# A change to a kernel

A Trainium2 kernel in raw Bass. Each change is traced through the code before it is run; then its result is given, and at the end why.

## The inputs

The reference program's inputs, by name, type and shape:

~~~text
x: float32 [8, 128, 512]
ctx_4096: float32 [8, 128, 512]
pos_BxS2: int32 [8, 128]
mask_BxSxS2_ik0: int32 [8, 128, 128]
mask_1x1xSxS2_ff0: float32 [1, 1, 128, 128]
mask_SxS2_bk0: bool [128, 128]
g_xattn: float32 [4]
g_ffn: float32 [4]
L0_xattn_Wq: float32 [512, 4096]
L0_xattn_Wk: float32 [512, 1024]
L0_xattn_Wv: float32 [512, 1024]
L0_xattn_Wo: float32 [4096, 512]
L0_ffn_base_W: float32 [512, 512]
L0_ffn_gate_W: float32 [28, 512]
L0_ffn_lora_A: float32 [28, 8, 512]
L0_ffn_lora_B: float32 [28, 512, 8]
L1_xattn_q_proj_w: float32 [4096, 512]
L1_xattn_k_proj_w: float32 [1024, 512]
L1_xattn_v_proj_w: float32 [1024, 512]
L1_xattn_o_proj_w: float32 [512, 4096]
L1_xattn_q_norm_w: float32 [128]
L1_xattn_k_norm_w: float32 [128]
L1_ffn_qweight: int32 [512, 512]
L1_ffn_scales: float32 [8192, 1]
L1_ffn_zeros: float32 [8192, 1]
L1_ffn_bias: float32 [512]
L2_xattn_w_q: float32 [512, 512]
L2_xattn_w_k: float32 [128, 512]
L2_xattn_w_v: float32 [128, 512]
L2_xattn_w_out: float32 [512, 512]
L2_ffn_gate_w: float32 [16, 512]
L2_ffn_w_gate_up: float32 [16, 256, 512]
L2_ffn_w_down: float32 [16, 512, 128]
L2_ffn_shared_w_gate_up: float32 [1024, 512]
L2_ffn_shared_w_down: float32 [512, 512]
L3_xattn_Wq: float32 [4096, 512]
L3_xattn_Wk: float32 [1024, 512]
L3_xattn_Wv: float32 [1024, 512]
L3_xattn_Wo: float32 [512, 4096]
L3_xattn_q_norm_w: float32 [128]
L3_xattn_k_norm_w: float32 [128]
L3_ffn_gate_w: float32 [8, 512]
L3_ffn_gate_b: float32 [8]
L3_ffn_expert_w: float32 [8, 512, 512]
L3_ffn_expert_b: float32 [8, 512]
~~~

## The kernel

This version passes the check below. Parts that the changes do not touch are left out, as marked.

~~~python
from collections import defaultdict
from contextlib import ExitStack
import numpy as np
import concourse.bass as bass
from concourse import mybir
F32 = mybir.dt.float32
F32R = mybir.dt.float32r
I32 = mybir.dt.int32
U8 = mybir.dt.uint8
BF16 = mybir.dt.bfloat16
ALU = mybir.AluOpType
ACT = mybir.ActivationFunctionType
AX = mybir.AxisListType.X
P = 128
NB = 8
T = NB * P
D = 512
CH = D // P
G = 8
R = 4
HG = R * P
# ... lines 22 to 29 left out
E2, SHARED_TILES = 16, 4
E3 = 8
TOP2 = 2
TILES2 = TOP2 * T // P + E2 - 1
TILES3 = T // P + E3 - 1
CLEAR = 512
BATCHES = ((0, 6), (6, NB))
# ... lines 37 to 41 left out
LO_ROW = 32
HL = E0 * RANK
# ... lines 44 to 49 left out
SCALE = float(P) ** -0.5
BLOCK = 32
BLOCKS = P // BLOCK
# ... lines 53 to 58 stand in the diff
        self.sem, self.by, self.made, self.numbers, self.counting = sem, by, 0, {}, True
    def of(self, key):
        return self.sem, self.by * (self.numbers.get(key, 0) if self.counting else self.numbers[key])
    def now(self, key):
        self.made += 1
        if self.counting:
            self.numbers[key] = self.made
        assert self.numbers[key] == self.made, key
        return self.sem, self.by
# ... lines 68 to 73 left out
class Schedule:
# ... lines 75 to 77 left out
        self.plan, self.landing, self.asked = [], [], 0
# ... lines 79 to 81 left out
        self.order = []
        self.first, self.units, self.five, self.tables = {}, {}, {}, {}
# ... lines 84 to 88 left out
    def at(self, i, order, name, *args, needs=(), frees=()):
        self.events[i].append((order, len(self.events[i]), name, args, needs, frees))
    def need(self, rows, i, order, kind="float"):
        numbers = [self.asked + m for m in range(len(rows))]
        self.asked += len(rows)
        self.plan.extend((i, order, n, half, kind, row) for n, row in zip(numbers, rows)
                         for half in range(2 if kind in ("float", "quantised") else 1))
        return numbers
    def norm(self, i, stage, b, late=False):
# ... lines 98 to 109 left out
    def attention(self, layer, first, base):
        lag = 6
        units = [(g, b) for g in range(G) for b in range(NB)]
        self.first[layer], self.units[layer] = first, units
        for u, (g, b) in enumerate(units):
# ... lines 115 to 124 left out
                    needs=[five[2], self.ctx[b]])
            self.at(i, 45 if ahead else 70, "project", layer, u, needs=five[0:2],
# ... lines 127 to 150 stand in the diff
    def small_heads(self, first, base):
        self.first[2] = first
# ... lines 153 to 190 left out
        low = self.need([base], done_at[0] + 1, 72)
# ... lines 192 to 212 left out
        first = done_at[-1] + 3
# ... lines 214 to 264 left out
    def ffn3(self, done_at, _):
# ... lines 266 to 274 left out
        first = done_at[-1] + 2
# ... lines 276 to 282 left out
        for j in range(EXTRA3):
            self.at(first + max(0, j - 2), 12, "fetch_weights3", j)
# ... lines 285 to 291 stand in the diff
            if s % 2 == 0:
                if KINDS[layer] == "plain":
# ... lines 294 to 314 left out
        self.plan.sort(key=lambda x: x[:4])
# ... lines 316 to 343 left out
        item = self.landing[0]
# ... lines 345 to 362 left out
    def run(self):
        one = {*self.ctx.values(), self.routers}
        self.fetch(-1)
        for n, order in enumerate((13, 14, 17, 18, 20, 21, 22)):
# ... lines 367 to 372 left out
            self.at(2 + n, 8, "late_constants", n)
        self.at(3, 71.5, "make_constants")
# ... lines 375 to 381 stand in the diff
                    now, engine = args
# ... lines 383 to 406 left out
def build(nc, io, out, sublayers=8):
    with ExitStack() as ctx:
        def sb(name, shape, dt=F32):
            return ctx.enter_context(nc.sbuf_tensor(name, shape, dt))
        def pb(name, width):
            return ctx.enter_context(nc.psum_tensor(name, [P, width], F32))
        signals = []
        def signal(name, by=1):
            signals.append(Signal(ctx.enter_context(nc.semaphore(name)), by))
            return signals[-1]
        plan = Schedule(sublayers)
        X = sb("X", [P, NB, XW])
        qk = sb("qk", [P, (R + 1) * P])
        sq = sb("sq", [P, (R + 1) * P])
        qT = [sb(f"qT_{k}", [P, HG], F32R) for k in "hl"]
# ... lines 422 to 428 stand in the diff
        pT = [sb(f"pT_{k}", [P, HG], F32R) for k in "hl"]
        oT = [sb(f"oT_{k}", [P, HG], F32R) for k in "hl"]
        tables = sb("tables", [P, NB, P])
        mask13 = sb("mask13", [P, P])
        mask2u = sb("mask2u", [P, P], U8)
# ... lines 434 to 447 stand in the diff
        pw = sb("pw", [P, 8])
# ... lines 449 to 453 left out
        nmx = sb("nmx", [P, 4, R])
# ... lines 455 to 458 left out
        with ExitStack() as until_last_layer:
            def early(name, shape, dt):
                return until_last_layer.enter_context(nc.sbuf_tensor(name, shape, dt))
# ... lines 462 to 469 left out
                mask0 = until_small_heads.enter_context(nc.sbuf_tensor("mask0", [P, NB, P], BF16))
# ... lines 471 to 477 left out
        before, ones = (mid[:, k * P:(k + 1) * P] for k in range(2, 4))
# ... lines 479 to 482 left out
        def f32(ap):
            return ap.bitcast(F32)
        def cols(n, width=P):
            return slice(n * width, (n + 1) * width)
# ... lines 487 to 531 left out
        kbd2 = [ring_slot(slot) for slot, _, _ in plan.lent[0:2]]
# ... lines 533 to 535 left out
        probs2 = [m[:, k, :] for m in (W, S) for k in range(2)]
        slots_x = nc.dram_tensor("slots_x", (E2 * T, XW), F32).ap()
# ... lines 538 to 557 stand in the diff
            signal(n) for n in ("ln_turned", "low", "low_turned", "ffn0", "ffn1", "logits", "gate_up", "down"))
        expanded = signal("expanded")
        ranked, counted, rows_turned, tile_done = (
            signal(n) for n in ("ranked", "counted", "rows_turned", "tile_done"))
        pv2 = signal("pv2")
# ... lines 563 to 569 stand in the diff
        den_summed2 = signal("den_summed2")
        const, stat, normed_x, xnT_lo, dequant, v_lo, summed, normed, roped_v, qT_lo, kT_lo = (
# ... lines 572 to 579 left out
        onehot_made, slot_made, tabled = (signal(n) for n in ("onehot", "slot", "tabled"))
        blocks_made, p_split = signal("blocks"), signal("p_split")
# ... lines 582 to 588 stand in the diff
        cleared, dispatch_in = signal("cleared", 16), signal("dispatch_in", 16)
        y_stored = [signal(f"y_stored{k}", 16) for k in range(2)]
        scattered = [signal(f"scattered{b}", 16) for b in range(4)]
        consts2_in = [signal(f"consts2_in{k}", 16) for k in range(2)]
        rows_in = [signal(f"rows_in{k}", 16) for k in range(4)]
        weight_in = [signal(f"weight_in{k}", 16) for k in range(4)]
        scales_in, cols_in = signal("scales_in", 16), signal("cols_in", 16)
        x_in = [signal(f"x_in{b}", 16) for b in range(NB)]
        small = {n: signal(f"{n}_in", 16) for n in ("ident", "g_xattn", "g_ffn", "pos", "mask0", "mask13", "mask2", "norm_w0",
                                                    "norm_w1", "norm_w2", "norm_w3", "groupmask", "gate_b", "rev", "bias")}
        def unit(layer, u):
            g, b = plan.units[layer][u]
            at = plan.first[layer] + u
            return KINDS[layer], g, b, at % 2, at % VSLOTS
# ... lines 603 to 610 left out
        def per_head(ap):
            return ap.rearrange("p (r k) -> p r k", r=R)
        def blocks_first(ap):
            return ap.rearrange("p (j h q) -> p h j q", j=BLOCKS, q=BLOCK)
        def by_block(ap):
            return ap.rearrange("p (i r q) -> p r i q", i=BLOCKS, q=BLOCK)
        def heads_first(ap):
            return ap.rearrange("p (r i q) -> p r i q", i=BLOCKS, q=BLOCK)
        def turned_keys(ap):
# ... lines 620 to 630 stand in the diff
            n, half, row = item["piece"], item["half"], item["row"]
# ... lines 632 to 680 left out
        def tensor_program(pe):
# ... lines 682 to 727 left out
            def turn_q(layer, u):
                kind, g, b, k, vs = unit(layer, u)
# ... lines 730 to 733 left out
                bank, name = key_bank(layer, u)
                bank_free(name)
# ... lines 736 to 742 stand in the diff
                    pe.matmul(B_s[:, cols(r, 2 * P)], qT[0][:, cols(r)], kT_both[:, :], start=True, stop=False)
                    t = pe.matmul(B_s[:, cols(2 * r)], qT[1][:, cols(r)], kT[0], start=False, stop=True)
                t.then_inc(*scored.now((layer, u)))
                read["sc"] = read["kT"] = sc_read.of((layer, u))
            def turn_p(layer, u):
# ... lines 748 to 1007 left out
        def scalar_program(act):
            v_reader, sq_reader, W_reader, S_reader, qT_reader, oT_reader, pT_reader, spare_reader = {}, [], {}, {}, [], [], [], []
            def copy(dst, src, scale=1.0):
                return act.activation(dst, src, ACT.Copy, scale=scale)
            def load_x(b):
                act.dma_start(X[:, b, 0:D], io["x"][b]).then_inc(*x_in[b].now(0))
            def load_small(name, dst, src):
                act.dma_start(dst, src).then_inc(*small[name].now(0))
            def rows(vec):
                return vec.partition_broadcast(P)
            def prologue():
# ... lines 1019 to 1021 left out
                load_small("mask0", S[:, :, :].rearrange("p s n -> p (s n)").bitcast(I32), io["mask0"])
            def late_constants(part):
# ... lines 1024 to 1030 stand in the diff
                    load_small("mask13", mask13[:, :], io["mask13"])
                else:
# ... lines 1033 to 1048 left out
            def split(i):
                item = plan.items[i]
                if item["kind"] == "quantised":
# ... lines 1052 to 1057 stand in the diff
                copy(halves(item)[0], landing_place(item)).then_inc(*piece_hi.now(i))
            def project(layer, u):
                kind, g, b, k, vs = unit(layer, u)
                act.wait_ge(*qkv.of((layer, u)))
# ... lines 1062 to 1072 left out
            def turn_q(layer, u):
                act.wait_ge(*qk_turned.of((layer, u)))
                for sem, value in qT_reader:
                    act.wait_ge(sem, value)
# ... lines 1077 to 1091 stand in the diff
                    act.wait_ge(*qk_turned.of(b - 1))
                else:
# ... lines 1094 to 1099 stand in the diff
                    act.wait_ge(*ffn1_done.of(NB - 1))
                if b > 1:
                    act.wait_ge(*v_group2.of((b - 2, G - 1)))
                copy(vall2[b % 2][0], B_qkv[:, HG + P:HG + 2 * P]).then_inc(*v_hi.now(b))
# ... lines 1104 to 1125 left out
            def turn_p2(c):
# ... lines 1127 to 1130 left out
                elif c % 2 == 0 and plan.lent[2 + p][1]:
                    by, key = plan.lent[2 + p][1]
# ... lines 1133 to 1135 left out
            def copy_o2(b):
                act.wait_ge(*pv2.of((4 * b + 3, 1)))
                for sem, value in oT_reader:
                    act.wait_ge(sem, value)
                copy(oT[0][:, :], B_oT[:, :]).then_inc(*oT_hi.now(b))
# ... lines 1141 to 1164 stand in the diff
                    W_reader[k] = [p_turned.of((layer, u))]
# ... lines 1166 to 1168 left out
            def turn_p(layer, u):
# ... lines 1170 to 1187 left out
            def low(b, part):
                if part == 0:
# ... lines 1190 to 1192 left out
                    copy(hs[:, b % 2, :], B_pt[:, 0:HL]).then_inc(*low_copied.now(b))
                if part == 5:
                    act.wait_ge(*low_gap.of(b))
# ... lines 1196 to 1201 stand in the diff
                spare_reader[:] = [ffn0_done.of(b)]
            def route2(b):
                act.wait_ge(*logits.of(("ffn2", b)))
# ... lines 1205 to 1266 left out
            def turn3(t):
# ... lines 1268 to 1270 left out
                elif t == 0:
                    act.wait_ge(*logits.of(("ffn3", NB - 1)))
                copy(xT3[t % 4], turn_banks3[t % 2][0][:, :]).then_inc(*rows_hi.now(t))
# ... lines 1274 to 1286 stand in the diff
                if route.made:
                    dve.wait_ge(route.sem, route.made)
            def stepped(ins):
                ins.then_inc(*route.now(route.made))
            def fill_mask0():
                dve.wait_ge(*small["mask0"].of(0))
                dve.tensor_scalar(mask0[:, :, :], S[:, :, :].rearrange("p s (b k) -> p (s b) k", k=P).bitcast(I32), 0.0,
                                  HIDE, ALU.is_equal, ALU.mult).then_inc(*const.now("mask0"))
# ... lines 1295 to 1301 stand in the diff
                dve.tensor_tensor(bias[:, :].rearrange("p (a n) -> p a n", n=P), same, same, ALU.subtract
                                  ).then_inc(*const.now("bias_zero"))
                dve.wait_ge(*small["bias"].of(0))
# ... lines 1305 to 1307 left out
                lo = bias[LO_ROW:LO_ROW + E3 + 1, :]
                sub(lo, biases[LO_ROW:, :], f32(lo)).then_inc(*const.now("bias_lo"))
            def ln_stats(stage, b):
# ... lines 1311 to 1321 left out
            def ln_apply(stage, b):
                _, mean, scale = mean_and_rstd(stage, b)
# ... lines 1324 to 1329 stand in the diff
                if stage == "ffn3":
                    return
# ... lines 1332 to 1335 left out
            def split(i):
# ... lines 1337 to 1350 left out
            def project(layer, u):
# ... lines 1352 to 1366 left out
                elif kind == "rope":
# ... lines 1368 to 1371 left out
                    if u < NB:
                        dve.wait_ge(*rope_in[b].of(0))
                    if u:
                        dve.wait_ge(*roped.of((layer, u - 1)))
# ... lines 1376 to 1382 stand in the diff
                    sub(lo, B_unit[:, HG + P:HG + 2 * P], f32(hi)).then_inc(*v_lo.now((layer, u)))
            def normalise(layer, u):
                kind, g, b, k, vs = unit(layer, u)
# ... lines 1386 to 1392 stand in the diff
                                  unit_bank(layer, u)[0][:, 0:HG + P].rearrange("p (h d) -> p h d", d=P),
                                  rn[:, k, 0:R + 1].unsqueeze(2).to_broadcast([P, R + 1, P]), ALU.mult
                                  ).then_inc(*normed.now((layer, u)))
            def fill_tables():
                dve.wait_ge(*small["mask2"].of(0))
                dve.wait_ge(*small["ident"].of(0))
                dve.tensor_copy(ident_r, ident[:, :])
                dve.tensor_scalar(mask2, mask2u[:, :], -1.0, -HIDE, ALU.add, ALU.mult).then_inc(*mask2_made.now(0))
# ... lines 1401 to 1420 stand in the diff
                dve.tensor_reduce(nmx[:, k, :], S3, AX, ALU.max, negate=True).then_inc(*maxed.now((layer, u)))
# ... lines 1422 to 1425 left out
            def turn_p(layer, u):
                dve.wait_ge(*pT_hi.of((layer, u)))
                sub(pT[1][:, :], B_pt[:, :], f32(pT[0][:, :])).then_inc(*pT_lo.now((layer, u)))
            def blocks_p(layer, u):
# ... lines 1430 to 1538 left out
            def ffn0(b):
                dve.wait_ge(*ffn0_done.of(b))
                add_to_x(b, ffn0_bank(b)[0], gates[:, 4:5], ("ffn0", b))
            def fill_pick():
# ... lines 1543 to 1548 stand in the diff
                add_to_x(b, B_qkv[:, 0:D], gates[:, 5:6], ("ffn1", b))
            def choose2(batch, part):
# ... lines 1551 to 1555 left out
                order = rev[:, 0:E2].unsqueeze(1).to_broadcast([P, n, E2])
# ... lines 1557 to 1601 left out
                dve.tensor_copy(slot2_i[:, :, at], slot2[:, :, at]).then_inc(*slot_made.now(("ffn2", batch)))
# ... lines 1603 to 1666 left out
                dve.tensor_tensor(per_row2[2], other, top, ALU.subtract).then_inc(*route_max.now("ffn2"))
# ... lines 1668 to 1674 left out
                dve.tensor_tensor(per_row2[8], per_row2[7], per_row2[3], ALU.mult).then_inc(*comb_made.now("ffn2"))
# ... lines 1676 to 1822 left out
                dve.tensor_scalar(hi, expert3[1][rows, :], lane3[rows, :], None, ALU.is_equal).then_inc(*tabled.now("hi"))
# ... lines 1824 to 1846 left out
            parts = {"fill_mask0": fill_mask0, "make_constants": make_constants, "copy_qkv2": project2, "turn_q2": turn_q2,
# ... lines 1848 to 1854 stand in the diff
                     "collect2": collect2, "up": up,
# ... lines 1856 to 1860 left out
        def pool_program(pool):
# ... lines 1862 to 1884 left out
            def project(layer, u):
# ... lines 1886 to 1895 left out
                elif kind == "rope":
# ... lines 1897 to 1899 left out
                    pool.wait_ge(*roped_v.of((layer, u)))
# ... lines 1901 to 1919 stand in the diff
                    pool.wait_ge(*small["groupmask"].of(0))
                if b > 1:
                    pool.wait_ge(*scored.of(2 * R * (b - 2) + 2 * R - 1))
                elif plan.lent[b][1]:
                    by, key = plan.lent[b][1]
# ... lines 1925 to 2017 left out
            def fetch_weights3(j):
# ... lines 2019 to 2025 left out
                sem = (*weight_in, rope_in[ROWS3])[j % 5]
# ... lines 2027 to 2029 left out
            def tile3(t):
                pool.wait_ge(*row_out.of(t))
                if t:
                    pool.wait_ge(*rope_in[(t - 1) % ROWS3].of(("out", t - 1)))
                row = rows3[t % ROWS3]
                pool.indirect_dma_start(out=out_rows, in_=row[:, 0:D], in_offset=None,
# ... lines 2036 to 2042 stand in the diff
            for name, args in plan.order:
                if name in parts:
                    parts[name](*args)
        def sync_program(sync):
# ... lines 2047 to 2075 left out
            def store_p(layer, u):
# ... lines 2077 to 2080 left out
                sync.dma_start(between_p[k].rearrange("(p n) -> p n", p=P), S[:, k, :]).then_inc(*p_stored[k].now((layer, u)))
            def load_p(layer, u):
                k = unit(layer, u)[3]
# ... lines 2084 to 2089 stand in the diff
                sync.dma_start(tables[:, :, :], io["groupcols"].partition_broadcast(P)).then_inc(*cols_in.now(0))
            def clear_slots(n):
                sync.dma_start(slots_x[n * CLEAR:(n + 1) * CLEAR, :], io["zero"]).then_inc(*cleared.now(n))
# ... lines 2093 to 2106 left out
            def fill_dispatch3():
                sync.wait_ge(*x_add.of(("ffn2", NB - 1, TOP2 - 1)))
                sync.dma_start(dispatch[:, 0:DISPATCH3], io["dispatch3"]).then_inc(*dispatch_in.now(0))
# ... lines 2110 to 2122 stand in the diff
        norm_order = [args for name, args in plan.order if name == "ln_apply"]
        ln_place = {args: n % 2 for n, args in enumerate(norm_order)}
# ... lines 2125 to 2136 left out
    return w.reshape(CH, P, -1).transpose(1, 0, 2)
def _two(w):
# ... lines 2139 to 2144 stand in the diff
    return full
def _two_rows(w):
# ... lines 2147 to 2158 left out
def _layout(i):
    pieces = _big(i["L0_xattn_Wq"], i["L0_xattn_Wk"], i["L0_xattn_Wv"], i["L0_xattn_Wo"])
    low = np.concatenate([i["L0_ffn_lora_A"].reshape(HL, D).T, i["L0_ffn_gate_W"].T], axis=1)
# ... lines 2162 to 2191 left out
        along(number)], axis=1)
# ... lines 2193 to 2198 left out
    return {
# ... lines 2200 to 2213 left out
        "g_ffn": i["g_ffn"],
        "pos": i["pos_BxS2"].T,
# ... lines 2216 to 2223 stand in the diff
        "ident": np.eye(P, dtype=np.float32),
        "groupmask": (groups[:, None] == np.arange(G)[None, :]).astype(np.float32),
# ... lines 2226 to 2233 left out
    io = {n[3:]: nc.dram_tensor(n, a.shape, mybir.dt.from_np(a.dtype), kind="ExternalInput").ap() for n, a in arrays.items()}
# ... lines 2235 to 2239 left out
~~~

## The check

Each version is built for the chip and then run in the instruction-level simulator with its race detector on. The run must end, and the outputs must be finite and agree with the reference within bounds. A version can fail by a data race, a semaphore race, a deadlock, NaN or inf, wrong values, a read of memory that it has not written, or a refusal by the build. The simulator fills memory that was never written with NaN and refuses most reads of bytes that still belong to an earlier tile.

## Change 1, to the kernel above

~~~diff
--- before.py
+++ after.py
@@ -53,6 +53,8 @@
 KINDS = ("rope", "norm", "plain", "norm")
 ASIDE = (0, 1), (0, 3), (3, 1)
 AHEAD = tuple((0, u) for u in range(1, 5))
+TURNED_BY_DMA = {(layer, u) for layer in (0, 1, 3) for u in range(NB, G * NB - 4)}
+LAST_BY_DMA = G * NB - 5
 TURNED_BY_PE = {*((0, u) for u in range(4)), *((3, u) for u in range(G * NB - 4, G * NB))}
 class Signal:
     def __init__(self, sem, by=1):
@@ -127,24 +129,39 @@
                     frees=[(n, "qkv", (layer, u), i + 0.7) for n in five[0:3]] if last else ())
             if KINDS[layer] == "norm":
                 self.at(i + 1, 6 if layer == 1 and u < NB else 10, "normalise", layer, u)
-            self.at(i + 1, 50, "turn_q", layer, u)
-            self.at(i + 1, 50, "split_k", layer, u)
-            self.at(i + 2, 40, "scores", layer, u)
-            self.at(i + 2, 41, "low_scores", layer, u)
-            self.at(i + 2, 56, "mask", layer, u)
-            self.at(i + 2, 71, "exp", layer, u)
-            self.at(i + 3, 9, "probs", layer, u)
-            if (layer, u) in TURNED_BY_PE:
-                self.at(i + lag - 2, 46 if u == 0 and (layer, 1) in AHEAD else 30, "turn_p", layer, u)
+            if (layer, u) in TURNED_BY_DMA:
+                self.at(i + 1, 10.2 if KINDS[layer] == "norm" else 11, "blocks_q", layer, u)
+                self.at(i + 1, 12, "store_q", layer, u)
+                self.at(i + 1, 72, "load_q", layer, u)
+                self.at(i + 2, 13, "split_k", layer, u)
+                self.at(i + 2, 13.5, "split_q", layer, u)
+                self.at(i + 2, 70.5, "scores", layer, u)
+                self.at(i + 3, 4, "mask", layer, u)
+                self.at(i + 3, 16, "exp", layer, u)
+                self.at(i + 3, 40, "probs", layer, u)
+                self.at(i + 3, 42, "blocks_p", layer, u)
+                self.at(i + 3, 42, "store_p", layer, u)
+                self.at(i + 3, 73, "load_p", layer, u)
+                self.at(i + 4, 45, "split_p", layer, u)
             else:
-                self.at(i + 3, 21, "blocks_p", layer, u)
-                self.at(i + 3, 21, "store_p", layer, u)
-                self.at(i + 3, 62, "load_p", layer, u)
-                self.at(i + lag - 2, 60, "split_p", layer, u)
+                self.at(i + 1, 50, "turn_q", layer, u)
+                self.at(i + 1, 50, "split_k", layer, u)
+                self.at(i + 2, 40, "scores", layer, u)
+                self.at(i + 2, 56, "mask", layer, u)
+                self.at(i + 2, 71, "exp", layer, u)
+                self.at(i + 3, 9, "probs", layer, u)
+                if (layer, u) in TURNED_BY_PE:
+                    self.at(i + lag - 2, 46 if u == 0 and (layer, 1) in AHEAD else 30, "turn_p", layer, u)
+                else:
+                    self.at(i + 3, 21, "blocks_p", layer, u)
+                    self.at(i + 3, 21, "store_p", layer, u)
+                    self.at(i + 3, 62, "load_p", layer, u)
+                    self.at(i + lag - 2, 60, "split_p", layer, u)
             self.at(i + lag - 1, 20, "times_v", layer, u)
             self.at(i + lag, 0, "attn_out", layer, u, needs=five[3:5],
                     frees=[(n, "attn_out", (layer, u), i + lag) for n in five[3:5]] if last else ())
-            self.at(i + lag, 10.5 if KINDS[layer] == "norm" else 0, "add_out", layer, u)
+            self.at(i + lag, 10.5 if KINDS[layer] == "norm" or i + lag - 1 - first in range(NB, LAST_BY_DMA + 1) else 0,
+                    "add_out", layer, u)
             if NB <= u < len(units) - NB:
                 self.steady.add(i)
         return [first + units.index((G - 1, b)) + lag for b in range(NB)]
@@ -285,7 +302,7 @@
         return done_at
     def lay_out(self, sublayers):
         self.ctx = {b: self.need([b], 1 + b, 70.5 if b else 69, "ctx")[0] for b in range(NB)}
-        self.routers = self.need([0], 40, 0, "routers")[0]
+        self.routers = self.need([0], 2 * G * NB + 10, 0, "routers")[0]
         first, row, done_at = 1, 0, [0] * NB
         for s in range(sublayers):
             layer = s // 2
@@ -375,7 +392,7 @@
         self.at(5, 74, "make_gates")
         for i in range(1, end + 1):
             for order in ((71, 90) if i < 7 else (15, 90) if i in self.steady else (5, 24, 46, 90)):
-                self.at(i, order, "next", i + order / 100, "dve" if order in (15, 46) else "pool")
+                self.at(i, order, "next", i + order / 100, "dve" if order == 46 else "pool")
         for i in range(end + 1):
             for _, _, name, args, needs, frees in sorted(self.events[i], key=lambda x: x[:2]):
                 if name == "next":
@@ -422,7 +439,10 @@
         kT_both = sb("kT", [P, 2 * P], F32R)
         kT = [kT_both[:, k * P:(k + 1) * P] for k in range(2)]
         v = [sb(f"v_{k}", [P, VSLOTS, P], F32R) for k in "hl"]
+        with ExitStack() as inner_units:
+            q_in = inner_units.enter_context(nc.sbuf_tensor("q_in", [P, BLOCKS, (R + 1) * BLOCK], F32))
         spare = [sb(f"spare_{k}", [P, 2 * P], F32R) for k in "hl"]
+        routers = [sb(f"routers_{k}", [P, CH * E2], F32R) for k in "hl"]
         hsT = [m[0:HL // 2, :] for m in spare]
         S = sb("S", [P, 2, HG])
         W = sb("W", [P, 2, HG])
@@ -434,14 +454,13 @@
         ident = sb("ident", [P, P])
         xn = sb("xn", [P, 2, XW])
         raw = sb("raw", [P, RAWS, HALF])
-        routers = [sb(f"routers_{k}", [P, CH * E2], F32R) for k in "hl"]
         bias = sb("bias", [P, D], F32R)
         pick1 = spare[1][:, P:2 * P]
         gates = sb("gates", [P, 8])
         comb = sb("comb", [P, NB, E2])
         pos = sb("pos", [P, NB], I32)
-        norm_w = sb("norm_w", [P, 4])
-        wqk = sb("wqk", [P, 2])
+        norm_w = sb("norm_w", [P, 8])
+        wqk = sb("wqk", [P, 4])
         groupmask = sb("groupmask", [P, G])
         gate_b = sb("gate_b", [P, E3])
         rev = sb("rev", [P, E0])
@@ -538,20 +557,27 @@
         out_rows = out.rearrange("b p d -> (b p) d")
         slots_y = nc.dram_tensor("slots_y", (TILES2 * P, D), F32).ap()
         between_p = [nc.dram_tensor(f"between_p{k}", (P * HG,), F32).ap() for k in range(2)]
+        between_q = [nc.dram_tensor(f"between_q{k}", (P * (HG + P),), F32).ap() for k in range(2)]
         scales = [tables[:, :, :].rearrange("p a n -> p (a n)")[:, h * HALF:(h + 1) * HALF] for h in range(2)]
         B_qkv = pb("B_qkv", 1024)
-        B_qT = pb("B_qT", 512)[:, :]
         B_s = pb("B_s", 1024)
         B_sc, B_kT = B_s[:, 0:512], B_s[:, 512:1024]
-        B_more = pb("B_more", 1024)
-        B_pt, B_oT = B_more[:, 0:512], B_more[:, 512:1024]
+        B_three = pb("B_three", 1536)
+        B_qT, B_pt, B_oT = (B_three[:, k * 512:(k + 1) * 512] for k in range(3))
+        B_more, B_other = B_three[:, 512:1536], B_three[:, 0:1024]
         def unit_bank(layer, u):
-            return (B_more, ("pt", "oT")) if (layer, u) in ASIDE else (B_qkv, ("qkv",))
+            if (layer, u) in ASIDE:
+                return B_more, ("pt", "oT")
+            return (B_other, ("qT", "pt")) if u % 2 and NB <= u < G * NB - NB else (B_qkv, ("qkv",))
         B_out = pb("B_out", 512)
         def probs_split(layer, u):
             return (pT_lo if (layer, u) in TURNED_BY_PE else p_split).of((layer, u))
         def key_bank(layer, u):
             return (B_pt[:, 0:P], "pt") if NB <= u < G * NB - 2 else (B_out[:, 0:P], "out")
+        def qk_read(layer, u):
+            return (q_blocks if (layer, u) in TURNED_BY_DMA else qk_turned).of((layer, u))
+        def q_split(layer, u):
+            return (q_low if (layer, u) in TURNED_BY_DMA else qT_lo).of((layer, u))
         qkv, qk_turned, scored, p_turned, pv, attn_out = (
             signal(n) for n in ("qkv", "qk_turned", "scored", "p_turned", "pv", "attn_out"))
         ln_turned, low_done, low_turned, ffn0_done, ffn1_done, logits, gate_up, down_done = (
@@ -563,7 +589,8 @@
         tanhed, xnT_hi, piece_hi, v_hi, qk_copied, squared, qT_hi, kT_hi, exped, pT_hi, oT_hi = (
             signal(n) for n in ("tanhed", "xnT_hi", "piece_hi", "v_hi", "qk_copied", "squared", "qT_hi", "kT_hi", "exped",
                                 "pT_hi", "oT_hi"))
-        rows_hi, low_scored = signal("rows_hi"), signal("low_scored")
+        rows_hi, q_blocks, q_low, low_masked, k_scaled = (signal(n) for n in ("rows_hi", "q_blocks", "q_low", "low_masked", "k_scaled"))
+        q_stored, q_loaded = ([signal(f"{n}{k}", 16) for k in range(2)] for n in ("q_stored", "q_loaded"))
         y_copied = {"act": signal("y_copied_act"), "dve": signal("y_copied_dve")}
         low_copied, gap_exp, route_exp, hsT_hi, tanh2, act_hi = (
             signal(n) for n in ("low_copied", "gap_exp", "route_exp", "hsT_hi", "tanh2", "act_hi"))
@@ -582,7 +609,7 @@
         p_stored, p_loaded = ([signal(f"{n}{k}", 16) for k in range(2)] for n in ("p_stored", "p_loaded"))
         variance, rstd_done, mean_square, rms, roped, probs, pw_made = (
             signal(n) for n in ("variance", "rstd", "mean_square", "rms", "roped", "probs", "pw"))
-        kbd_made2, v_group2, masked = signal("kbd2"), signal("v_group2"), signal("masked")
+        kbd_made2, v_group2 = signal("kbd2"), signal("v_group2")
         piece_lo = {"dve": signal("piece_lo_dve"), "pool": signal("piece_lo_pool")}
         rope_in = [signal(f"rope{b}", 16) for b in range(NB)]
         landed = [signal(f"landed{k}", 16) for k in range(RAWS)]
@@ -620,11 +647,14 @@
             return ap.rearrange("p (a j) -> p j a", j=BLOCKS)
         def block_keys(ap):
             return ap.rearrange("p (j a) -> p j a", j=BLOCKS)
-        def key_columns(layer, u):
-            bank = key_bank(layer, u)[0]
-            return bank if (layer, u) in TURNED_BY_PE else turned_keys(bank)
-        def key_rows(layer, u, ap):
-            return ap if (layer, u) in TURNED_BY_PE else block_keys(ap)
+        def key_weights(layer, u):
+            which = layer - 1 + ((layer, u) in TURNED_BY_DMA)
+            return wqk[:, which:which + 1]
+        queries_in = q_in[:, :, 0:R * BLOCK].rearrange("p i (r q) -> p r i q", q=BLOCK)
+        keys_in = q_in[:, :, cols(R, BLOCK)].rearrange("p i (a j) -> p j i a", j=BLOCKS)
+        q_turns = xn[:, :, :].rearrange("p a n -> p (a n)")[:, 0:HG + P]
+        def keys_by_part(ap):
+            return ap.rearrange("p (j i a) -> p j i a", j=BLOCKS, i=BLOCKS)
         score_parts = B_s[:, :].rearrange("p (r a k) -> p r a k", r=R, a=2)
         out_bank2 = B_qkv[:, 0:D]
         def halves(item):
@@ -736,7 +766,7 @@
                 pe.transpose(bank, qk[:, cols(R)], ident[:, :]).then_inc(*qk_turned.now((layer, u)))
                 read["qT"], read[name] = qT_lo.of((layer, u)), kT_lo.of((layer, u))
             def scores(layer, u):
-                pe.wait_ge(*qT_lo.of((layer, u)))
+                pe.wait_ge(*q_split(layer, u))
                 pe.wait_ge(*kT_lo.of((layer, u)))
                 bank_free("sc", "kT")
                 for r in range(R):
@@ -1024,7 +1054,7 @@
                 if part == 0:
                     load_small("bias", W[0:LO_ROW + E3 + 1, 0, :], io["bias"])
                     for n in range(4):
-                        load_small(f"norm_w{n}", norm_w[:, n:n + 1], io["norm_w"][n])
+                        load_small(f"norm_w{n}", norm_w[:, 2 * n:2 * n + 2], io["norm_w"][n])
                 elif part == 1:
                     load_small("g_xattn", gates[:, 0:4], rows(io["g_xattn"]))
                     load_small("g_ffn", gates[:, 4:8], rows(io["g_ffn"]))
@@ -1052,6 +1082,9 @@
                     act.wait_ge(*dequant.of(("scale", i)))
                 else:
                     act.wait_ge(*landed[item["raws"][0]].of(i))
+                if item["kind"] == "routers":
+                    act.wait_ge(*q_low.of((1, LAST_BY_DMA)))
+                    act.wait_ge(*kT_lo.of((1, LAST_BY_DMA)))
                 if item["half"] == 0 and item["kind"] in ("float", "quantised") and item["freed"]:
                     by, key = item["freed"]
                     act.wait_ge(*freed_by[by].of(key))
@@ -1077,15 +1110,27 @@
                 copy(qT[0][:, :], B_qT).then_inc(*qT_hi.now((layer, u)))
             def split_k(layer, u):
                 kind = KINDS[layer]
-                act.wait_ge(*qk_turned.of((layer, u)))
+                by_dma = (layer, u) in TURNED_BY_DMA
+                act.wait_ge(*(q_loaded[unit(layer, u)[3]] if by_dma else qk_turned).of((layer, u)))
                 for sem, value in qT_reader:
                     act.wait_ge(sem, value)
                 if layer == 3 and u == 0:
                     act.wait_ge(*kbd_made2.of(NB - 1))
-                scale = wqk[:, layer // 2:layer // 2 + 1] if kind == "norm" else 1.0
+                scale = key_weights(layer, u) if kind == "norm" else 1.0
                 if kind == "norm" and u == 0:
                     act.wait_ge(*const.of("wqk"))
-                copy(key_rows(layer, u, kT[0]), key_columns(layer, u), scale).then_inc(*kT_hi.now((layer, u)))
+                if by_dma:
+                    if kind == "norm":
+                        copy(keys_in, keys_in, scale).then_inc(*k_scaled.now((layer, u)))
+                        act.wait_ge(*k_scaled.of((layer, u)))
+                    copy(keys_by_part(kT[0]), keys_in).then_inc(*kT_hi.now((layer, u)))
+                else:
+                    copy(block_keys(kT[0]), turned_keys(key_bank(layer, u)[0]), scale).then_inc(*kT_hi.now((layer, u)))
+            def split_q(layer, u):
+                act.wait_ge(*q_loaded[unit(layer, u)[3]].of((layer, u)))
+                for sem, value in qT_reader:
+                    act.wait_ge(sem, value)
+                copy(heads_first(qT[0][:, :]), queries_in).then_inc(*qT_hi.now((layer, u)))
             def project2(b):
                 act.wait_ge(*qkv.of(b))
                 if b:
@@ -1094,6 +1139,8 @@
                     act.wait_ge(*qk_turned.of((1, len(plan.units[1]) - 1)))
                 copy(qk[:, :], B_qkv[:, 0:HG + P]).then_inc(*qk_copied.now(b))
                 if b == 0:
+                    act.wait_ge(*q_low.of((1, LAST_BY_DMA)))
+                    act.wait_ge(*kT_lo.of((1, LAST_BY_DMA)))
                     for sem, value in spare_reader:
                         act.wait_ge(sem, value)
                 if b == 1:
@@ -1141,24 +1188,16 @@
                 oT_reader[:] = [attn_out.of(b)]
             def scores(layer, u):
                 qT_reader[:] = [scored.of((layer, u))]
-            def low_scores(layer, u):
-                k = unit(layer, u)[3]
-                act.wait_ge(*scored.of((layer, u)))
-                if layer == 0 and u == 0:
-                    act.wait_ge(*const.of("mask0"))
-                if layer == 3 and u < 2:
-                    for t in range(TILES2 - 2, TILES2):
-                        act.wait_ge(*y_stored[t % 2].of((2, t)))
-                elif k in S_reader:
-                    act.wait_ge(*S_reader[k])
-                copy(per_head(S[:, k, :]), score_parts[:, :, 1, :], SCALE).then_inc(*low_scored.now((layer, u)))
             def exp(layer, u):
                 kind, g, b, k, vs = unit(layer, u)
                 act.wait_ge(*maxed.of((layer, u)))
                 for token in W_reader.get(k, ()):
                     act.wait_ge(*token)
                 for r in range(R):
-                    t = act.activation(W[:, k, cols(r)], S[:, k, cols(r)], ACT.Exp, bias=nmx[:, k, r:r + 1],
+                    probs_r, scores_r = W[:, k, cols(r)], S[:, k, cols(r)]
+                    if (layer, u) in TURNED_BY_PE:
+                        probs_r, scores_r = turned_keys(probs_r), block_keys(scores_r)
+                    t = act.activation(probs_r, scores_r, ACT.Exp, bias=nmx[:, k, r:r + 1],
                                        accum_out=den[:, k, r:r + 1])
                 t.then_inc(*exped.now((layer, u)))
                 if (layer, u) in TURNED_BY_PE:
@@ -1196,6 +1235,9 @@
                     act.activation(r1[:, 3:4], r1[:, 2:3], ACT.Exp).then_inc(*gap_exp.now(b))
             def turn_low(b):
                 act.wait_ge(*low_turned.of(b))
+                if b == 0:
+                    act.wait_ge(*q_low.of((0, LAST_BY_DMA)))
+                    act.wait_ge(*kT_lo.of((0, LAST_BY_DMA)))
                 for sem, value in spare_reader:
                     act.wait_ge(sem, value)
                 copy(hsT[0], B_kT[0:HH, 0:2 * P]).then_inc(*hsT_hi.now(b))
@@ -1274,13 +1316,14 @@
             prologue()
             parts = {"copy_qkv2": project2, "turn_q2": turn_q2, "exp2": exp2, "turn_p2": turn_p2, "oT2": copy_o2,
                      "load_x": load_x, "late_constants": late_constants, "make_gates": make_gates, "make_constants": make_constants, "ln_turn": ln_turn,
-                     "split": split, "project": project, "turn_q": turn_q, "split_k": split_k, "scores": scores, "low_scores": low_scores, "exp": exp, "turn_p": turn_p, "split_p": split_p, "times_v": times_v, "low": low,
+                     "split": split, "project": project, "turn_q": turn_q, "split_k": split_k, "split_q": split_q, "scores": scores, "exp": exp, "turn_p": turn_p, "split_p": split_p, "times_v": times_v, "low": low,
                      "turn_low": turn_low, "route2": route2, "weigh2": weigh2, "turn2": turn2, "load_rows2": load_rows2, "expand2": expand2,
                      "turn_act2": turn_act2, "contract2": contract2, "up": up, "turn3": turn3}
             for name, args in plan.order:
                 if name in parts:
                     parts[name](*args)
         def vector_program(dve):
+            S_reader = {}
             def sub(dst, a, b):
                 return dve.tensor_tensor(dst, a, b, ALU.subtract)
             def then():
@@ -1295,7 +1338,7 @@
             def make_constants():
                 for n in range(4):
                     dve.wait_ge(*small[f"norm_w{n}"].of(0))
-                dve.tensor_tensor(wqk[:, :], norm_w[:, 0:2], norm_w[:, 2:4], ALU.mult).then_inc(*const.now("wqk"))
+                dve.tensor_tensor(wqk[:, :], norm_w[:, 0:4], norm_w[:, 4:8], ALU.mult).then_inc(*const.now("wqk"))
                 biases = W[0:LO_ROW + E3 + 1, 0, :]
                 dve.wait_ge(*small["ident"].of(0))
                 same = ident[:, :].unsqueeze(1).to_broadcast([P, D // P, P])
@@ -1324,6 +1367,9 @@
                 dve.wait_ge(*rstd_done.of((stage, b)))
                 if ln_turned.numbers and normed_x.made > 1:
                     dve.wait_ge(ln_turned.sem, normed_x.made - 1)
+                if stage in ("ffn0", "ffn1", "ffn3") and b < 2:
+                    layer = int(stage[3:])
+                    dve.wait_ge(*q_stored[unit(layer, LAST_BY_DMA)[3]].of((layer, LAST_BY_DMA)))
                 dve.tensor_scalar(normed_rows(stage, b), X[:, b, 0:D], mean, scale, ALU.subtract, ALU.mult
                                   ).then_inc(*normed_x.now((stage, b)))
             def ln_turn(stage, b):
@@ -1376,7 +1422,7 @@
                     dve.tensor_tensor(sq3.rearrange("p h (a d) -> p h a d", a=2), bank.rearrange("p h (a d) -> p h a d", a=2),
                                       cos, ALU.mult)
                     if u:
-                        dve.wait_ge(*qk_turned.of((layer, u - 1)))
+                        dve.wait_ge(*qk_read(layer, u - 1))
                     dve.tensor_tensor(qk3[:, :, 0:half], bank[:, :, half:P], sin, ALU.mult)
                     dve.tensor_tensor(qk3[:, :, half:P], bank[:, :, 0:half], sin, ALU.mult).then_inc(*roped_v.now((layer, u)))
                     dve.wait_ge(*roped_v.of((layer, u)))
@@ -1386,7 +1432,7 @@
                 dve.wait_ge(*rms.of((layer, u)))
                 dve.wait_ge(*v_lo.of((layer, u)))
                 if u or layer == 1:
-                    dve.wait_ge(*qk_turned.of((layer, u - 1) if u else (0, len(plan.units[0]) - 1)))
+                    dve.wait_ge(*(qk_read(layer, u - 1) if u else qk_read(0, len(plan.units[0]) - 1)))
                 else:
                     dve.wait_ge(*rows_turned.of((2, TILES2 - 1)))
                 dve.tensor_tensor(qk[:, :].rearrange("p (h d) -> p h d", d=P),
@@ -1401,20 +1447,45 @@
             def turn_q(layer, u):
                 dve.wait_ge(*qT_hi.of((layer, u)))
                 sub(qT[1][:, :], B_qT, f32(qT[0][:, :])).then_inc(*qT_lo.now((layer, u)))
+            def blocks_q(layer, u):
+                k = unit(layer, u)[3]
+                dve.wait_ge(*{"rope": roped, "norm": normed}[KINDS[layer]].of((layer, u)))
+                if u == NB:
+                    dve.wait_ge(*ln_turned.of((f"attn{layer}", NB - 1)))
+                else:
+                    dve.wait_ge(*q_stored[1 - k].of((layer, u - 1)))
+                dve.transpose(blocks_first(q_turns), qk[:, :].rearrange("p (h j q) -> p h j q", j=BLOCKS, q=BLOCK)
+                              ).then_inc(*q_blocks.now((layer, u)))
             def split_k(layer, u):
-                kind, g, b, k, vs = unit(layer, u)
-                bank = key_columns(layer, u)
-                hi, lo = (key_rows(layer, u, m) for m in kT)
+                kind = KINDS[layer]
+                if (layer, u) in TURNED_BY_DMA:
+                    turned, (hi, lo) = keys_in, (keys_by_part(m) for m in kT)
+                else:
+                    turned, (hi, lo) = turned_keys(key_bank(layer, u)[0]), (block_keys(m) for m in kT)
                 dve.wait_ge(*kT_hi.of((layer, u)))
-                if kind == "rope":
-                    sub(lo, bank, f32(hi)).then_inc(*kT_lo.now((layer, u)))
+                if kind == "rope" or (layer, u) in TURNED_BY_DMA:
+                    sub(lo, turned, f32(hi)).then_inc(*kT_lo.now((layer, u)))
                 else:
-                    dve.scalar_tensor_tensor(out=lo, in0=bank, scalar=wqk[:, layer // 2:layer // 2 + 1], in1=f32(hi),
+                    dve.scalar_tensor_tensor(out=lo, in0=turned, scalar=key_weights(layer, u), in1=f32(hi),
                                              op0=ALU.mult, op1=ALU.subtract).then_inc(*kT_lo.now((layer, u)))
             def mask(layer, u):
-                k = unit(layer, u)[3]
+                kind, g, b, k, vs = unit(layer, u)
                 S3 = per_head(S[:, k, :])
-                dve.wait_ge(*masked.of((layer, u)))
+                m = mask0[:, b, :] if kind == "rope" else mask13[:, :]
+                dve.wait_ge(*scored.of((layer, u)))
+                if layer == 0 and u == 0:
+                    dve.wait_ge(*const.of("mask0"))
+                if layer == 1 and u == 0:
+                    dve.wait_ge(*small["mask13"].of(0))
+                if layer == 3 and u < 2:
+                    for t in range(TILES2 - 2, TILES2):
+                        dve.wait_ge(*y_stored[t % 2].of((2, t)))
+                elif k in S_reader:
+                    dve.wait_ge(*S_reader[k])
+                S_reader[k] = (exped if (layer, u) in TURNED_BY_PE else p_stored[k]).of((layer, u))
+                dve.scalar_tensor_tensor(out=S3, in0=score_parts[:, :, 1, :], scalar=SCALE, in1=m.unsqueeze(1).to_broadcast([P, R, P]),
+                                         op0=ALU.mult, op1=ALU.add).then_inc(*low_masked.now((layer, u)))
+                dve.wait_ge(*low_masked.of((layer, u)))
                 dve.scalar_tensor_tensor(out=S3, in0=score_parts[:, :, 0, :], scalar=SCALE, in1=S3, op0=ALU.mult, op1=ALU.add
                                          ).then_inc(*sc_read.now((layer, u)))
                 dve.wait_ge(*sc_read.of((layer, u)))
@@ -1543,6 +1614,7 @@
                 row, lo_row = (ident[:, c:c + 1].to_broadcast([P, P]) for c in (E3, LO_ROW + E3))
                 dve.wait_ge(*small["ident"].of(0))
                 dve.wait_ge(*ffn0_done.of(NB - 1))
+                dve.wait_ge(*q_low.of((1, LAST_BY_DMA)))
                 dve.tensor_tensor(pick1, row, lo_row, ALU.add).then_inc(*pick_made.now(0))
             def ffn1(b):
                 dve.wait_ge(*ffn1_done.of(b))
@@ -1848,7 +1920,7 @@
                      "max2": max2, "sum2": sum2, "turn_p2": turn_p2,
                      "oT2": copy_o2, "add_out2": project_out2,
                      "ln_stats": ln_stats, "ln_apply": ln_apply, "ln_turn": ln_turn, "split": split, "project": project,
-                     "normalise": normalise, "fill_tables": fill_tables, "turn_q": turn_q, "split_k": split_k, "mask": mask,
+                     "normalise": normalise, "fill_tables": fill_tables, "turn_q": turn_q, "blocks_q": blocks_q, "split_k": split_k, "mask": mask,
                      "probs": denominators, "turn_p": turn_p, "blocks_p": blocks_p, "times_v": times_v, "add_out": output, "low": low,
                      "turn_low": turn_low, "ffn0": ffn0, "fill_pick": fill_pick, "ffn1": ffn1, "choose2": choose2, "both2": both2_made,
                      "slots2": slots2, "table2": table2, "weigh2": weigh2, "apply2": apply2, "expand2": expand2, "contract2": contract2,
@@ -1901,19 +1973,10 @@
                     pool.tensor_tensor(qk3[:, :, 0:half], sq3[:, :, 0:half], qk3[:, :, 0:half], ALU.subtract)
                     pool.tensor_tensor(qk3[:, :, half:P], sq3[:, :, half:P], qk3[:, :, half:P], ALU.add
                                        ).then_inc(*roped.now((layer, u)))
-            def low_scores(layer, u):
-                kind, g, b, k, vs = unit(layer, u)
-                S3 = per_head(S[:, k, :])
-                m = mask0[:, b, :] if kind == "rope" else mask13[:, :]
-                if layer == 1 and u == 0:
-                    pool.wait_ge(*small["mask13"].of(0))
-                pool.wait_ge(*low_scored.of((layer, u)))
-                if (layer, u) in TURNED_BY_PE:
-                    S4 = S[:, k, :].rearrange("p (r a j) -> p r a j", r=R, j=BLOCKS)
-                    by_token = m.rearrange("p (j a) -> p a j", j=BLOCKS).unsqueeze(1).to_broadcast([P, R, BLOCK, BLOCKS])
-                    pool.tensor_tensor(S4, S4, by_token, ALU.add).then_inc(*masked.now((layer, u)))
-                else:
-                    pool.tensor_tensor(S3, S3, m.unsqueeze(1).to_broadcast([P, R, P]), ALU.add).then_inc(*masked.now((layer, u)))
+            def split_q(layer, u):
+                pool.wait_ge(*qT_hi.of((layer, u)))
+                pool.tensor_tensor(heads_first(qT[1][:, :]), queries_in, heads_first(f32(qT[0][:, :])), ALU.subtract
+                                   ).then_inc(*q_low.now((layer, u)))
             def turn_q2(b):
                 pool.wait_ge(*kT_lo.of(b))
                 if b == 0:
@@ -2036,7 +2099,7 @@
                                         out_offset=bass.IndirectOffsetOnAxis(ap=row[:, D + 2:D + 3].bitcast(I32), axis=0)
                                         ).then_inc(*rope_in[t % ROWS3].now(("out", t)))
             prologue()
-            parts = {"rope": rope, "ln_stats": ln_stats, "split": split, "project": project, "low_scores": low_scores, "probs": normalise_p, "split_p": split_p,
+            parts = {"rope": rope, "ln_stats": ln_stats, "split": split, "project": project, "split_q": split_q, "probs": normalise_p, "split_p": split_p,
                      "turn_q2": turn_q2, "group_v2": group_v2, "sum2": sum2, "scatter2": scatter2,
                      "fetch_weights2": fetch_weights2, "fetch_rows2": fetch_rows2, "gather2": gather2, "scatter3": scatter3,
                      "fetch_rows3": fetch_rows3, "fetch_weights3": fetch_weights3, "tile3": tile3}
@@ -2084,6 +2147,25 @@
                 sync.wait_ge(*p_stored[k].of((layer, u)))
                 sync.dma_start(W[:, k, :].rearrange("p (i n) -> p i n", i=BLOCKS),
                                between_p[k].rearrange("(i p n) -> p i n", i=BLOCKS, p=P)).then_inc(*p_loaded[k].now((layer, u)))
+            def store_q(layer, u):
+                k = unit(layer, u)[3]
+                sync.wait_ge(*q_blocks.of((layer, u)))
+                if q_loaded[k].made:
+                    sync.wait_ge(q_loaded[k].sem, q_loaded[k].by * q_loaded[k].made)
+                sync.dma_start(between_q[k].rearrange("(p n) -> p n", p=P), q_turns).then_inc(*q_stored[k].now((layer, u)))
+            def load_q(layer, u):
+                k = unit(layer, u)[3]
+                sync.wait_ge(*q_stored[k].of((layer, u)))
+                if u > NB:
+                    sync.wait_ge(*q_low.of((layer, u - 1)))
+                    sync.wait_ge(*kT_lo.of((layer, u - 1)))
+                elif layer == 1:
+                    sync.wait_ge(*ffn0_done.of(NB - 1))
+                elif layer == 3:
+                    sync.wait_ge(*v_group2.of((NB - 1, G - 1)))
+                    sync.wait_ge(*logits.of(("ffn2", NB - 1)))
+                sync.dma_start(q_in[:, :, :], between_q[k].rearrange("(i p n) -> p i n", i=BLOCKS, p=P)
+                               ).then_inc(*q_loaded[k].now((layer, u)))
             def fill_tables():
                 last = max(i["id"] for i in plan.items if i["kind"] == "quantised")
                 sync.wait_ge(*dequant.of(("scale", last)))
@@ -2110,13 +2192,13 @@
             def load_weights3(e):
                 sync.wait_ge(*qkv.of((3, len(plan.units[3]) - 1)))
                 sync.dma_start(weight3(e), io["experts"][cols(e), :]).then_inc(*x_in[e].now("w"))
-            parts = {"load": load, "store_p": store_p, "load_p": load_p, "fill_tables": fill_tables, "clear_slots": clear_slots,
+            parts = {"load": load, "store_p": store_p, "load_p": load_p, "store_q": store_q, "load_q": load_q, "fill_tables": fill_tables, "clear_slots": clear_slots,
                      "fill_dispatch2": fill_dispatch2, "load_weights2": load_weights2, "contract2": contract2,
                      "fill_dispatch3": fill_dispatch3, "load_weights3": load_weights3}
             for name, args in plan.order:
                 if name in parts:
                     parts[name](*args)
-            for done in (*landed, *p_stored, *p_loaded, scales_in, cols_in, cleared, *consts2_in, dispatch_in, *y_stored, *scattered, *rows_in, *weight_in, *x_in, *small.values(), *rope_in):
+            for done in (*landed, *p_stored, *p_loaded, *q_stored, *q_loaded, scales_in, cols_in, cleared, *consts2_in, dispatch_in, *y_stored, *scattered, *rows_in, *weight_in, *x_in, *small.values(), *rope_in):
                 if done.made:
                     sync.wait_ge(done.sem, done.by * done.made)
         x_last = {}
@@ -2139,6 +2221,8 @@
     return [w[:, 0:2].reshape(P, PIECE), w[:, 2:4].reshape(P, PIECE)]
 def _keys_by_block(mask):
     return np.ascontiguousarray(mask.reshape(*mask.shape[:-1], BLOCK, BLOCKS).swapaxes(-1, -2)).reshape(mask.shape)
+def _dims_by_block(w):
+    return np.stack([w, w.reshape(BLOCKS, BLOCK).T.reshape(P)], axis=1)
 def _pad(w):
     full = np.zeros((P, PIECE), np.float32)
     full[:w.shape[0], :w.shape[1]] = w
@@ -2216,8 +2300,8 @@
         "mask0": _keys_by_block(i["mask_BxSxS2_ik0"].transpose(1, 0, 2)).reshape(P, NB * P),
         "mask13": _keys_by_block(i["mask_1x1xSxS2_ff0"].reshape(P, P)),
         "mask2": i["mask_SxS2_bk0"].view(np.int32),
-        "norm_w": np.stack([i["L1_xattn_q_norm_w"], i["L3_xattn_q_norm_w"], i["L1_xattn_k_norm_w"],
-                            i["L3_xattn_k_norm_w"]])[:, :, None],
+        "norm_w": np.stack([_dims_by_block(i["L1_xattn_q_norm_w"]), _dims_by_block(i["L3_xattn_q_norm_w"]),
+                            _dims_by_block(i["L1_xattn_k_norm_w"]), _dims_by_block(i["L3_xattn_k_norm_w"])]),
         "bias": _two_rows(np.concatenate([i["L3_ffn_expert_b"], i["L1_ffn_bias"][None, :]])),
         "gate_b": i["L3_ffn_gate_b"],
         "rope": np.concatenate([cos, sin], axis=1).astype(np.float32),
~~~

### Trace

1. Hunks, in order.
- Constants: `TURNED_BY_DMA` (layers 0, 1, 3; u from 8 to 59) and `LAST_BY_DMA` = 59.
- `attention`: DMA units get new events `blocks_q`, `store_q`, `load_q`, `split_q` and new orders. `low_scores` goes, and `add_out` is moved.
- `lay_out`/`run`: the routers piece moves from step 40 to step 138, and some "next" slots go to pool.
- SBUF: `q_in` comes from an ExitStack closed before `spare` and `routers` are allocated. `norm_w` and `wqk` widen.
- DRAM and PSUM: `between_q` is new. `B_qT`, `B_pt`, `B_oT` become slices of `B_three`. `B_other` takes odd middle units.
- Signals: `q_blocks`, `q_low`, `low_masked`, `k_scaled`, `q_stored`, `q_loaded` are added; `low_scored` and `masked` are removed.
- PE `scores` waits on `q_split`.
- Act: waits in `split`, `project2`, `turn_low`; new `split_k` and `split_q`; `low_scores` removed; `exp` permutes PE units.
- DVE: `wqk`, `ln_apply`, `rope`, `normalise`, `blocks_q`, `split_k`, `mask`, `fill_pick`.
- Pool: `low_scores` becomes `split_q`. Sync: `store_q`, `load_q`, final waits. Host: `norm_w` gets two columns per vector.

2. Does `q_in` fit the bytes it aliases? It takes 4 × 160 × 4 = 2560 bytes per partition. `spare` takes 2 × 256 × 4 = 2048 and `routers` 2 × 64 × 4 = 512, together 2560. It lies exactly over the three, so each of their users must be ordered against `load_q`.

3. Users of those bytes. The layer 0 low-rank step writes `hsT` after `act.wait_ge(*q_low.of((0, LAST_BY_DMA)))` and the matching `kT_lo`. Layer 1's first load waits `ffn0_done.of(NB - 1)`. The routers split waits for `q_low` and `kT_lo` of (1, 59). Layer 3's first load waits `v_group2` and the ffn2 logits. Whether ffn3 reads `routers` is in lines left out.

4. `fill_pick` writes `spare[1][:, P:2P]`, bytes 1536 to 2047. These cover part of block 2's keys (1792 to 1919). It waits `q_low.of((1, 59))` but not `kT_lo`. `kT_lo` is DVE's own earlier read, and DVE waited `kT_hi` for it, so Act's read is behind, provided `fill_pick` comes after `split_k`; whether a later wait covers DVE's own read is not traced here. Its scheduled place is left out, and the verdict does not rest on it.

5. `q_turns` uses `xn` columns 0 to 639, and `xn` holds 2·XW with XW at least 512. `blocks_q` at u = 8 waits `ln_turned` of the last attention norm; later units wait the preceding `q_stored`. The next `ln_apply` for b < 2 waits `q_stored` of unit 59. No gap is found there.

6. PSUM. `B_three` is 1536 floats, three 2 KiB banks, the same count as `B_qT` plus `B_more`. `B_other` covers qT and pt, and the names `("qT", "pt")` go to the bank bookkeeping. Odd units stop at 55, while `turn_q` resumes at 60. The PE project lines that use the names are left out.

7. `mask` now reads PSUM as `in0` and SBUF as `in1`: one PSUM tensor input, as the Trainium skill's PSUM page requires. Its second instruction waits `low_masked`, which is needed because that skill says Vector program order alone does not make a read-after-write safe. `S_reader` waits `p_stored[k]` two units back, or `exped` for PE units.

8. Steady DMA units, with f the layer's `first`. Unit 20 starts at f+20. Its `blocks_q`, `store_q`, `load_q` run in step f+21. `split_k` (13), `split_q` (13.5) and `scores` (70.5) run in f+22. Unit 21's splits come in f+23, order 13. Act's bookkeeping `scores` sets `qT_reader[:] = [scored.of((layer, u))]` at f+22/70.5, before them. Unit 21 therefore waits `scored(20)` before overwriting `qT` and `kT`. The middle holds.

9. Entry into the DMA range: unit 7 is old style, with scores at f+9/40. Unit 8 splits at f+10/13. `qT_reader` already names unit 7. Entry holds.

10. Does the exit from the range hold? Unit 59 is the last DMA unit: `split_k` at f+61/13, `split_q` at f+61/13.5, `scores` at f+61/70.5. Unit 60 is not in the set, so it uses `self.at(i + 1, 50, "turn_q", layer, u)` and the same for `split_k`, that is f+61, order 50. Events within a step are sorted by order, so every engine meets unit 60's `turn_q` and `split_k` (50) before unit 59's `scores` (70.5).

11. Which waits protect unit 59's operands then? On Act, `turn_q(60)` is `act.wait_ge(*qk_turned.of((layer, u)))`, then the `qT_reader` waits, then `copy(qT[0][:, :], B_qT)`. `qT_reader` was last set at f+60/70.5 by unit 58, so the value awaited is `scored(58)`. `scored(59)` is not waited on.

12. Could `qk_turned(60)` imply it? On PE, `turn_q(60)` stands at f+61/50 and the matmuls of `scores(59)` at f+61/70.5. The transposes are issued and complete before those matmuls, since matmuls complete in program order by the Trainium skill's TensorE page. So `qk_turned(60)` fires before `scored(59)`. No hidden wait in PE's `turn_q` on `scored(59)` could help, for PE would then wait on its own later instruction.

13. Could another engine supply the order? Act's earlier work in f+61 includes `split_q(59)` and `exp(58)` (order 16), which depends on `scored(58)` only. DVE's `rope` or `normalise` for unit 60 waits `qk_read(59)` = `q_blocks(59)`, which is early. Nothing in that chain names `scored(59)`.

14. The clash is then concrete. PE `scores(59)` reads `qT[0]`, `qT[1]` and `kT_both` after `q_low(59)` and `kT_lo(59)`. Act's copies for unit 60 write `qT[0]` and `kT[0]`, and DVE's `sub(qT[1][:, :], B_qT, ...)` writes `qT[1]`. Moreover Pool's `split_q(59)` reads `qT[0]` and writes `qT[1]`, and Act's `turn_q(60)` does not wait `q_low(59)`. PE's reads are not ordered against these writes, nor is Pool's read of `qT[0]` against Act's. The same happens at u = 59/60 in layers 0, 1 and 3.

15. Could it be a deadlock instead? Unit 60's turns do not need unit 59's scores, and `scores(59)` needs only signals made earlier in the step. It proceeds, so the cycle does not close.

16. Weighing. The overwrite of `qT` and `kT` at the exit from the DMA range, first in layer 0, is unordered on every schedule and follows from printed orders and waits. The race detector is expected to report it. Wrong scores for unit 59 would follow if the run went on. Less certain are `fill_pick`'s place and any late use of `routers`, both in unseen lines. The forecast is a data race on `qT` or `kT` between units 59 and 60.

Verdict before the run: it fails with a data race (chance of passing: 7 in 100).

### Result

The version failed with a data race.

~~~text
RaceCondition: Single-core race (core 0)
WRITE(qT_h) without proper synchronization with prior op READ(qT_h) which is Pool instruction #400, but this WRITE is only synchronized with Pool instructions through #399.
Prior Instruction I-33590 :  PL TensorTensor wait:S[qT_hi]>=60 out=[dt.float32r@qT_l_set:[[512, 128], [1, 512]]] in=[dt.float32@q_in_set:[[640, 128], [32, 4], [160, 4], [1, 32]], dt.float32@qT_h_set:[[512, 128], [1, 512]]] op=AluOpType.subtract  update:S[q_low]++1
Current Instruction I-19349 : ACT Activation wait:S[scored]>=59 out=[dt.float32r@qT_h_set:[[512, 128], [1, 512]]] in=[dt.float32@B_three_set:[[1536, 128], [1, 512]], 0, 1, 0] func=ActivationFunctionType.Copy  update:S[qT_hi]++1
~~~

## Trying a fix

Steps 10, 11 and 14 found it. ACT's `scored>=59` counts layer 0's units 0 to 58 and its input is `B_three`, so its write is `turn_q(60)`; Pool's `qT_hi>=60` marks `split_q(59)`. Placing `scores(59)` before order 50 makes `qT_reader` name it, protecting both `qT` and `kT`.

~~~diff
--- before.py
+++ after.py
@@ -136,5 +136,5 @@
                 self.at(i + 2, 13, "split_k", layer, u)
                 self.at(i + 2, 13.5, "split_q", layer, u)
-                self.at(i + 2, 70.5, "scores", layer, u)
+                self.at(i + 2, 40 if u == LAST_BY_DMA else 70.5, "scores", layer, u)
                 self.at(i + 3, 4, "mask", layer, u)
                 self.at(i + 3, 16, "exp", layer, u)
~~~

ACT's turn of unit 60 will wait for `scored(59)`, and PE's scores already wait for `q_low(59)` and `kT_lo(59)`, which covers Pool and DVE too. Order 40 follows the splits at 13 and 13.5 and `mask(58)` at 4, so no circular wait appears. The same line serves layers 0, 1 and 3. The remaining risk is a fault hidden until now in left-out lines, such as bank bookkeeping or late use of `routers`. Chance of passing: 83 in 100.

The patched version passed the check.

The pass bears out the forecast: no fault in left-out lines showed in the simulator; the patched version was not run on a chip. The patch is a cure, since Act's awaited value now follows unit 59's reads. It gives up only that unit's late place, in three layers: PE now meets its scores before the `project` at order 70. Giving every DMA unit's `scores` order 40 would also supply the order.

## Why change 1 failed

The deciding rule is in the code's own waits: a turn waits for whatever `qT_reader` was last set to, so with no other wait on that unit's readers, a unit's turns must stand after the previous unit's `scores`. Before the change 40 came ahead of 50 in every step. The Trainium skill's overview calls unsynchronised access to one memory a real hazard.

The fault could show on a chip: Act may overwrite `qT[0]` before Pool or PE has read unit 59's values (not run).

The trace in hindsight. The forecast was right. Steps 10 and 11 decided it, and step 14 named the very pair; its PE and `kT` pairs are likely too, but the message does not name them.

Step 2 is false in "over the three": `spare` and `routers` are two tensors each, four in all. Step 4 is false in "cover part of block 2's keys": bytes 1792 to 1919 lie wholly inside 1536 to 2047. Step 13 is false in "depends on `scored(58)` only": `exp` waits for `maxed` and the `W_reader` tokens as well.

Steps 3, 4 and 6 left doubts on unseen lines (routers, `fill_pick`, the PE project). The patched version kept those parts and passed, which settles them for the simulator only.

To carry over. When a change gives some units of a software pipeline a different order, trace the first unit of that range and the first unit after it: check that its overwrites of shared buffers still come after the bookkeeping that records the previous unit's readers, or are held by another wait on those readers.
